# A change to a kernel

A Trainium2 kernel in raw Bass. Each change is traced through the code before it is run; then its result is given, and at the end why.

## The inputs

The reference program's inputs, by name, type and shape:

~~~text
x: float32 [3125, 256]
src: int32 [53125]
dst: int32 [53125]
edge_attr_128: float32 [53125, 128]
L0_gnn_W0: float32 [512, 406]
L0_gnn_b0: float32 [406]
L0_gnn_W1: float32 [406, 323]
L0_gnn_b1: float32 [323]
L0_gnn_W2: float32 [323, 256]
L0_gnn_b2: float32 [256]
L0_gnn_Wg: float32 [128, 256]
L1_gnn_W1: float32 [256, 256]
L1_gnn_b1: float32 [256]
L1_gnn_W2: float32 [256, 256]
L1_gnn_b2: float32 [256]
L2_gnn_W1l: float32 [256, 256]
L2_gnn_b1l: float32 [256]
L2_gnn_W1r: float32 [256, 256]
L2_gnn_W2l: float32 [256, 256]
L2_gnn_b2l: float32 [256]
L2_gnn_W2r: float32 [256, 256]
L2_gnn_W3l: float32 [256, 256]
L2_gnn_b3l: float32 [256]
L2_gnn_W3r: float32 [256, 256]
L3_gnn_W: float32 [256, 256]
L3_gnn_b: float32 [256]
~~~

## The kernel

This version passes the check below. Parts that the changes do not touch are left out, as marked.

~~~python
import math
from contextlib import ExitStack
import concourse.bass as bass
from concourse import mybir
F32 = mybir.dt.float32
F32R = mybir.dt.float32r
BF16 = mybir.dt.bfloat16
I32 = mybir.dt.int32
ALU = mybir.AluOpType
ACT = mybir.ActivationFunctionType
P = 128
NODES = 3125
T = 25
NP = P * T
D = 256
KD = D // P
# ... lines 17 to 19 left out
EP = G * GC * C
# ... lines 21 to 24 left out
LOW = slice(2 * H1R, H1Q)
H2, H2T, H2P = 324, 3, 108
SW = D + 1
MW = D + 2
B = 5
TB = T // B
BW = TB * P
NW = BW // 2
SLOTS = 11
EXACT = 256
OB = 16
ON = G * GC // OB
BK = T * B
RW = D + 4
NST = 544
# ... lines 40 to 46 stand in the diff
    if not (isinstance(value, int) and value <= 0):
        eng.wait_ge(sem, value)
class Chain:
    def __init__(self, eng, sem):
        self.eng, self.sem, self.base, self.n = eng, sem, 0, 0
    def start(self, base):
        self.base, self.n = base, 0
    def link(self, ins):
        self.note(ins)
        self.settle()
    def note(self, ins):
        self.n += 1
        ins.then_inc(self.sem, 1)
# ... lines 60 to 63 left out
def build(nc, xT, x, src_col, dst_col, edge_T, W0, b0, W1, b1, W2b, Wg, gW, gb1, gb2, Wl, bl, Wr, W3, b3, out):
    ctx = ExitStack()
    with ctx:
        def sb(name, shape, dt=F32, c=ctx):
            return c.enter_context(nc.sbuf_tensor(name, shape, dt))
        def sem(name, c=ctx):
            return c.enter_context(nc.semaphore(name))
# ... lines 71 to 79 left out
        bank = ctx.enter_context(nc.psum_tensor("bank", [P, 8 * 512], F32))
        psum = [bank[:, i * 512:(i + 1) * 512] for i in range(8)]
# ... lines 82 to 84 left out
        inv_src = sb("inv_src", [P, T])
        inv_dst = sb("inv_dst", [P, T])
        dinv = sb("dinv", [P, T])
        R_buf = sb("R_buf", [P, T * D])
        R = R_buf[:].rearrange("p (a c) -> p a c", a=T)
        T_buf = sb("T_buf", [P, 2 * KD * BW])
# ... lines 91 to 99 stand in the diff
            def esem(name):
                return sem(name, ec)
            edge_i = esb("edge_i", [P, 2, G * GC], I32)
            meta = esb("meta", [P, G * GC, 4])
            bucket_b = esb("bucket_b", [P, G * GC], BF16)
            p_b, a_b = esb("p_b", [P, G * GC], BF16), esb("a_b", [P, G * GC], BF16)
# ... lines 106 to 113 left out
            with ExitStack() as sc:
                def ssb(name, shape, dt=F32):
                    return sb(name, shape, dt, sc)
                def ssem(name):
                    return sem(name, sc)
                oh_s, oh_d = ssb("oh_s", [P, 4, OB, T], BF16), ssb("oh_d", [P, 4, OB, B], BF16)
                src_b, block_b = (ssb(n, [P, G * GC], BF16) for n in ("src_b", "block_b"))
                found = ssb("found", [T, GC, B])
                spread = ssb("spread", [T, GC, T, B])
                s_spread = ssem("s_spread")
                w0, w0h, w0l = (ssb(n, [P, 2 * KD, H1]) for n in ("w0", "w0h", "w0l"))
                xh, xl = (ssb(n, [P, 3, KD, P]) for n in ("xh", "xl"))
                s_w0h, s_w0l, s_xh, s_xl = (ssem(n) for n in ("s_w0h", "s_w0l", "s_xh", "s_xl"))
                b0_b = ssb("b0_b", [P, H1])
                xt = ssb("xt", [P, TB, KD, P])
                p_out = ssb("p_out", [P, TB, H1])
                q_out = ssb("q_out", [P, TB, H1])
                xf, qf, rf, mf = (ssb(n, [P, 2, G * GC]) for n in ("xf", "qf", "rf", "mf"))
                qi = ssb("qi", [P, 2, G * GC], I32)
                block_f, bucket_f, local = (ssb(n, [P, G * GC]) for n in ("block_f", "bucket_f", "local"))
                iota_s = ssb("iota_s", [P, NST])
                ones_f = ssb("ones_f", [P, P])
                tot4, base4 = ssb("tot4", [P, GC, BK]), ssb("base4", [P, GC, BK])
                tot, full, part, steps_r = (ssb(n, [P, BK]) for n in ("tot", "full", "part", "steps_r"))
                full_i = ssb("full_i", [P, BK], I32)
                totT, stepsT, jumpT = (ssb(n, [P, P]) for n in ("totT", "stepsT", "jumpT"))
                endT = ssb("endT", [P, 1])
                turned = ssb("turned", [P, 5])
# ... lines 142 to 149 stand in the diff
                s_ohv, s_tot = ssem("s_ohv"), ssem("s_tot")
                s_pq, s_pe, s_qe = ssem("s_pq"), ssem("s_pe"), ssem("s_qe")
                s_rows, s_turn, s_cols, s_sums, s_pre = (ssem(n) for n in ("s_rows", "s_turn", "s_cols", "s_sums", "s_pre"))
                s_tab, s_tev, s_base = ssem("s_tab"), ssem("s_tev"), ssem("s_base")
                s_xt = [ssem(f"s_xt{j}") for j in range(TB)]
                s_out = [ssem(f"s_out{j}") for j in range(TB)]
# ... lines 156 to 162 left out
                def _(sp):
# ... lines 164 to 167 left out
                    def load(n, j):
                        sp.dma_start(xt[:, j], xT_v[:, :, n * P:(n + 1) * P]).then_inc(s_xt[j], 16)
                    for j in range(TB):
                        load(j, j)
                    for n in range(T):
# ... lines 173 to 177 left out
                        if n + TB < T:
                            sp.wait_ge(s_xl, n + 1)
                            load(n + TB, j)
# ... lines 181 to 183 left out
                def _(pe):
                    pe.wait_ge(s_w0l, 1)
                    pe.wait_ge(s_cg, 5)
                    def totals(n):
                        pe.wait_ge(s_ohv, n + 1)
                        for slot in (n % 2, 2 + n % 2):
                            for c in range(OB):
                                at = c % GC * B
                                mm = pe.matmul(psum[7][0:T, at:at + B], oh_s[:, slot, c], oh_d[:, slot, c],
                                               start=(n == 0 and slot == 0 and c == 0),
                                               stop=(n == HN - 1 and slot >= 2 and c >= OB - GC),
                                               skip_group_check=True)
                        mm.then_inc(s_tot, 1)
                    def table(k):
                        what, half = k // 2, k % 2
                        wait(pe, s_tev, k)
                        cols = slice(half * NH, (half + 1) * NH)
                        lhs = [ones_f[0:BK - 1, :], jumpT[0:BK, 0:1], sign[0:BK - 1, 0:1]][what]
                        rows, used = (P if what == 0 else 1), (BK if what == 1 else BK - 1)
                        pe.matmul(psum[7][0:rows, 0:NH], lhs, ended[0:used, cols], start=True, stop=True,
                                  skip_group_check=True).then_inc(s_tab, 1)
                    for n in range(T):
# ... lines 206 to 220 left out
                        if n == AT_ROWS:
                            pe.wait_ge(s_spread, 1)
                            pe.matmul(psum[6][:, 0:GC * BK], ones_f[0:T, :], spread[:].rearrange("p c a b -> p (c a b)"),
                                      start=True, stop=True, skip_group_check=True).then_inc(s_tot, 1)
                        if n == AT_COLS:
                            pe.wait_ge(s_rows, 1)
                            pe.transpose(psum[7][0:BK, 0:P], tot[:], ident[:])
                            pe.transpose(psum[7][0:BK, P:2 * P], steps_r[:], ident[:]).then_inc(s_turn, 1)
                        if n == AT_SUMS:
# ... lines 230 to 234 left out
                            pe.matmul(psum[7][:, P:P + BK], stepsT[0:BK, :], upper[0:BK, 0:BK],
                                      start=True, stop=True, skip_group_check=True).then_inc(s_sums, 1)
                        if n >= AT_TAB:
                            if n == AT_TAB:
                                pe.wait_ge(s_pre, 1)
                                pe.matmul(psum[6][:, 0:GC * BK], ident[:], base4[:].rearrange("p c b -> p (c b)"),
                                          start=True, stop=False, skip_group_check=True).then_inc(s_base, 1)
# ... lines 242 to 246 left out
                def _(act):
# ... lines 248 to 253 left out
                    def round_x(n):
# ... lines 255 to 257 left out
                        act.copy(xh[:, n % 3].bitcast(F32R), xt[:, n % TB]).then_inc(s_xh, 1)
                    act.wait_ge(s_w, 32)
                    act.copy(w0h[:].bitcast(F32R), w0[:]).then_inc(s_w0h, 1)
                    round_x(0)
                    round_x(1)
                    for n in range(T):
# ... lines 264 to 268 left out
                        act.copy(p_out[:, j], psum[2 * (n % 3)][:, 0:H1]).then_inc(s_pe, 1)
                        if n == TB:
                            act.wait_ge(s_wl, 7 * 16)
                            act.copy(w1h[:, 0:H1F].bitcast(F32R), w1[:, 0:H1F]).then_inc(s_hi, 1)
                            act.copy(w1h[0:H1Q, H1F].bitcast(F32R), w1[0:H1Q, H1F]).then_inc(s_hi, 1)
                            act.copy(w2h[:].bitcast(F32R), w2[:]).then_inc(s_hi, 1)
                @block.gpsimd
                def _(pool):
                    pool.iota(iota[:], [[1, BW]], base=0, channel_multiplier=0,
# ... lines 278 to 285 left out
                    pool.iota(iota_s[:], [[1, NST]], base=0, channel_multiplier=0,
# ... lines 287 to 292 left out
                                           ).then_inc(s_xl, 1)
                    pool.wait_ge(s_cg, 7)
                    pool.wait_ge(s_xl, T)
                @block.vector
                def _(v):
                    ch = Chain(v, s_cd)
                    v.memset(ones_b[:], 1.0)
# ... lines 300 to 308 stand in the diff
                    ch.note(v.tensor_copy(iota_b[:], iota[:, 0:P]))
                    v.tensor_copy(before_b[:], upper[:])
                    v.tensor_scalar(rest_b[:], upper[:], -1.0, 1.0, ALU.mult, ALU.add)
                    for j, every in enumerate((slice(B - 1, BK - 1, 2 * B), slice(2 * B - 1, BK - 1, 2 * B),
                                               slice(0, BK - 1, 3), slice(1, BK - 1, 3), slice(2, BK - 1, 3))):
                        ch.note(v.tensor_reduce(turned[:, j:j + 1], ident[:, every], mybir.AxisListType.X, ALU.add))
# ... lines 315 to 321 stand in the diff
                    v.wait_ge(s_w0h, 1)
                    v.tensor_tensor(w0l[:].bitcast(F32R), w0[:], w0h[:], ALU.subtract).then_inc(s_w0l, 1)
                    ch.link(v.scalar_tensor_tensor(rf[:], qf[:], -float(T), xf[:], ALU.mult, ALU.add))
                    ch.link(v.tensor_scalar(mf[:], rf[:], float(T), None, ALU.is_ge))
                    ch.link(v.tensor_tensor(qf[:], qf[:], mf[:], ALU.add))
                    ch.link(v.scalar_tensor_tensor(rf[:], mf[:], -float(T), rf[:], ALU.mult, ALU.add))
                    ch.link(v.tensor_scalar(mf[:], rf[:], 0.0, None, ALU.is_lt))
                    ch.link(v.tensor_tensor(qf[:], qf[:], mf[:], ALU.subtract))
                    ch.link(v.scalar_tensor_tensor(rf[:], mf[:], float(T), rf[:], ALU.mult, ALU.add))
# ... lines 331 to 338 left out
                    ch.link(v.tensor_scalar(block_f[:], a_d, float(TB), None, ALU.is_ge))
                    for k in range(2, B):
                        ch.link(v.scalar_tensor_tensor(block_f[:], a_d, float(TB * k), block_f[:], ALU.is_ge, ALU.add))
                    shifted(1)
                    ch.link(v.scalar_tensor_tensor(bucket_f[:], a_s, float(B), block_f[:], ALU.mult, ALU.add))
                    ch.note(v.tensor_copy(src_b[:], a_s))
                    ch.note(v.tensor_copy(block_b[:], block_f[:]))
# ... lines 346 to 349 left out
                    def record():
                        flat_meta = lambda k: meta[:, :, k:k + 1].rearrange("p n o -> p (n o)")
                        ch.note(v.tensor_copy(p_b[:], p_d))
                        ch.note(v.tensor_copy(a_b[:], a_d))
                        ch.note(v.scalar_tensor_tensor(flat_meta(1), bucket_f[:], float(P), p_s, ALU.mult, ALU.add))
                        ch.link(v.scalar_tensor_tensor(local[:], a_d, float(P), p_d, ALU.mult, ALU.add))
                        ch.note(v.scalar_tensor_tensor(flat_meta(2), block_f[:], -float(BW), local[:],
                                                       ALU.mult, ALU.add))
                    def spread_out():
# ... lines 359 to 361 left out
                        v.tensor_tensor(spread[:], found[:].unsqueeze(2).broadcast_to(shape),
                                        ident[0:T, 0:T].unsqueeze(1).unsqueeze(3).broadcast_to(shape), ALU.mult
                                        ).then_inc(s_spread, 1)
                    def weights_low(step):
                        v.wait_ge(s_hi, 3)
                        mid = slice(H1R, 2 * H1R)
# ... lines 368 to 373 left out
                    def bucket_rows():
                        v.wait_ge(s_tot, HN + 1)
                        ch.link(v.tensor_copy(tot4[:].rearrange("p c b -> p (c b)"), psum[6][:, 0:GC * BK]))
                        ch.link(v.tensor_reduce(tot[:], tot4[:].rearrange("p c b -> p b c"),
                                                mybir.AxisListType.X, ALU.add))
                        ch.link(v.tensor_scalar(part[:], tot[:], 1.0 / C, None, ALU.mult))
# ... lines 380 to 385 left out
                    def bucket_columns():
                        v.wait_ge(s_turn, 1)
                        ch.note(v.tensor_copy(totT[0:BK], psum[7][0:BK, 0:P]))
                        ch.link(v.tensor_copy(stepsT[0:BK], psum[7][0:BK, P:2 * P]))
                        v.scalar_tensor_tensor(jumpT[0:BK], stepsT[0:BK], -float(C), totT[0:BK], ALU.mult, ALU.add
                                               ).then_inc(s_cols, 1)
                    def bucket_sums():
                        v.wait_ge(s_sums, 1)
                        ch.link(v.tensor_tensor(endT[0:BK], psum[7][0:BK, 3 * P:3 * P + 1], stepsT[0:BK, 0:1], ALU.add))
                        ch.note(v.tensor_scalar(ended[0:BK], iota_s[0:BK], endT[0:BK], None, ALU.is_ge))
                        ch.link(v.tensor_tensor(ends[0:1, :, 0:B],
                                                psum[7][0:1, P:P + BK].rearrange("p (a b) -> p a b", b=B),
                                                steps_r[0:1].rearrange("p (a b) -> p a b", b=B), ALU.add))
                        ch.note(v.memset(ends[0:1, T - 1, B - 1:B], NST))
                        ch.link(v.tensor_copy(base4[:, 0], psum[7][:, 0:BK]))
# ... lines 401 to 404 left out
                    def table(k):
                        what, half = k // 2, k % 2
                        cols = slice(half * NH, (half + 1) * NH)
                        got = psum[7][0:1, 0:NH]
                        v.wait_ge(s_tab, k + 1)
                        if what == 0:
                            ch.note(v.tensor_tensor(marked[0:1, cols], got, fours[0:1, cols], ALU.mult))
                            v.tensor_scalar(first_key[:, cols], psum[7][:, 0:NH], float(P), None, ALU.mult
                                            ).then_inc(s_tev, 1)
                            ch.settle()
                            at = slice(half * NH // 4, (half + 1) * NH // 4)
                            ch.link(v.tensor_reduce(words_f[0:1, at],
                                                    marked[0:1, cols].rearrange("p (k u) -> p k u", u=4),
                                                    mybir.AxisListType.X, ALU.add))
                            ch.note(v.tensor_copy(turn_words[0:1, at], words_f[0:1, at]))
                        elif what == 1:
                            v.scalar_tensor_tensor(row_f[0:1, cols], iota_s[0:1, cols], float(C), got,
                                                   ALU.mult, ALU.add).then_inc(s_tev, 1)
# ... lines 423 to 435 stand in the diff
                        if 0 <= m < HN:
                            wait(v, s_tot, m - 1)
                            for q in range(2):
                                at = slice((2 * m + q) * OB, (2 * m + q + 1) * OB)
                                for hot, width, of in ((oh_s, T, src_b), (oh_d, B, block_b)):
                                    last = v.tensor_tensor(hot[:, 2 * q + m % 2],
                                                           iota_b[:, 0:width].unsqueeze(1).broadcast_to([P, OB, width]),
                                                           of[:, at].unsqueeze(2).broadcast_to([P, OB, width]),
# ... lines 444 to 468 left out
            gidx = esb("gidx", [P, 2, 2, GC], I32)
            eT = esb("eT", [P, 2, GC * C])
            rows_out = esb("rows_out", [P, 2, GC, RW])
            sidx = esb("sidx", [P, 2, GC], I32)
            in_bucket = esb("in_bucket", [P, 2, GC, BK], BF16)
            in_p = esb("in_p", [P, 2, GC, P], BF16)
            in_a = esb("in_a", [P, 2, GC, T], BF16)
            ranked = esb("ranked", [P, GC, BK])
# ... lines 477 to 482 left out
            s_hot, s_rank, s_took, s_next, s_place = (esem(n) for n in ("s_hot", "s_rank", "s_took", "s_next", "s_place"))
# ... lines 484 to 487 left out
            class Turn:
                def __init__(self, it, a):
                    self.it, self.a = it, a
                def group(self, k):
                    return 2 * self.it + (self.a + k)
# ... lines 493 to 508 left out
            def _(sp):
                sp.dma_start(msgs[EP:EP + P, :], inert[:]).then_inc(s_in, 16)
                def body(t):
                    j, z = t.group(0), t.slot(0)
                    wait(sp, s_L2, (j - 1) * GC)
                    sp.dma_start(eT[:, z], edge_T[:, bass.ds(j * (GC * C), GC * C)]).then_inc(s_eT[z], 16)
# ... lines 515 to 517 left out
            def _(pool):
# ... lines 519 to 528 left out
                def body(t):
                    if t.has(-2) and t.has(1):
                        pool.wait_ge(s_L2, t.group(-2) * GC + 3)
                    if t.has(3):
                        pool.wait_ge(s_idx, t.group(3) + 1)
                        wait(pool, s_add, (t.group(3) - 1) * GC)
                        stand_alone(pool, s_up)
                        for c in range(GC):
                            gather(t, c, p_tab, 0, p_in)
                    if t.has(0):
                        pool.wait_ge(s_L1, H2T * t.group(0) + 1)
                        stand_alone(pool, s_up)
                    if t.has(3):
                        for c in range(GC):
                            gather(t, c, q_tab, 1, q_in)
                    ending = isinstance(t.it, int) and t.group(0) >= G
                    if t.has(-2):
                        pool.wait_ge(s_place, t.group(-2) + 1)
                        if not ending:
                            if t.has(-1):
                                pool.wait_ge(s_L2, t.group(-1) * GC + 1)
                            pool.wait_ge(s_msg, (t.group(-2) + 1) * GC)
                            stand_alone(pool, s_up)
                        for c in range(GC):
                            if ending:
                                pool.wait_ge(s_msg, t.group(-2) * GC + c + 1)
                                stand_alone(pool, s_up)
                            scatter(t, c)
# ... lines 557 to 561 left out
            def _(pe):
# ... lines 563 to 576 left out
                def first(t, m):
# ... lines 578 to 583 left out
                    cols = slice(m * H2P, (m + 1) * H2P)
# ... lines 585 to 606 left out
                def places_before(t):
# ... lines 608 to 610 left out
                    pe.wait_ge(s_hot, j + 1)
                    add_to_ranks(t, before_b).then_inc(s_rank, 1)
                def places_after(t):
# ... lines 614 to 616 left out
                    if t.has(0):
                        pe.wait_ge(s_hot, j + 2)
                    at = isinstance(j, int)
# ... lines 620 to 624 left out
                def body(t):
                    transposes(t, 0)
                    transposes(t, 1)
                    first(t, 0)
                    places_before(t)
                    transposes(t, 2)
                    first(t, 1)
                    transposes(t, 3)
                    second(t, 0)
                    second(t, 1)
                    first(t, 2)
                    second(t, 2)
                    second(t, 3)
                    places_after(t)
                edge_loop(pe, body, -1, 3, G - 1, G + 1)
            @blk.scalar
            def _(act):
# ... lines 642 to 654 left out
                def second_tanh(t, m):
# ... lines 656 to 658 left out
                    rows = H2P - 1 if m == H2T - 1 else H2P
# ... lines 660 to 663 left out
                    act.activation(hidden2h[0:rows, z, m].bitcast(F32R), src, ACT.Tanh,
                                   bias=b1c[0:rows, m:m + 1]).then_inc(s_hi2, 1)
                    act.wait_ge(s_hi2, H2T * j + m + 1)
                    act.activation(src, src, ACT.Tanh, bias=b1c[0:rows, m:m + 1]).then_inc(s_th2, 1)
                def gate_out(t, c):
# ... lines 669 to 673 left out
                    act.copy(gate[:, c], bO[c % 2][:, D:2 * D]).then_inc(s_gt, 1)
                def body(t):
                    first_tanh(t, 0)
                    first_tanh(t, 1)
                    second_tanh(t, 0)
                    first_tanh(t, 2)
                    second_tanh(t, 1)
                    first_tanh(t, 3)
                    gate_out(t, 0)
                    gate_out(t, 1)
                    second_tanh(t, 2)
                    gate_out(t, 2)
                    gate_out(t, 3)
                edge_loop(act, body, -1, 3, G - 1, G + 1)
            @blk.vector
            def _(v):
                ch = Chain(v, s_vc)
                def table_rows(z, g):
                    at = bass.ds(g * GC, GC)
                    v.tensor_copy(gidx[:, z], edge_i[:, :, at]).then_inc(s_idx, 1)
# ... lines 694 to 732 left out
                def one_hots(t):
# ... lines 734 to 736 left out
                    at = bass.ds(j * GC, GC)
# ... lines 738 to 741 left out
                    v.tensor_tensor(in_bucket[:, z], count_to[:, 0:BK].unsqueeze(1).broadcast_to([P, GC, BK]),
                                    bucket_b[:, at].unsqueeze(2).broadcast_to([P, GC, BK]), ALU.is_equal
                                    ).then_inc(s_hot, 1)
                def places(t):
# ... lines 746 to 749 left out
                    v.tensor_tensor(ranked[:], bR[:, 0:GC * BK].rearrange("p (c b) -> p c b", c=GC), in_bucket[:, z],
                                    ALU.mult).then_inc(s_took, 1)
# ... lines 752 to 757 left out
                    v.tensor_copy(rows_out[:, z, :, D:RW], meta[:, bass.ds(j * GC, GC), :]).then_inc(s_place, 1)
                def message(t, c):
# ... lines 760 to 763 left out
                    v.tensor_tensor(rows_out[:, z, c, 0:D], bO[c % 2][:, 0:D], gate[:, c],
                                    ALU.mult).then_inc(s_msg, 1)
                def body(t):
                    one_hots(t)
                    first_low(t, 0)
                    first_low(t, 1)
                    add(t, 0)
                    second_low(t, 0)
                    places(t)
                    first_low(t, 2)
                    add(t, 1)
                    second_low(t, 1)
                    first_low(t, 3)
                    add(t, 2)
                    message(t, 0)
                    message(t, 1)
                    add(t, 3)
                    second_low(t, 2)
                    message(t, 2)
                    message(t, 3)
# ... lines 784 to 800 left out
        S = {n: sem("a_" + n) for n in "w0 wl wt pc g ev gt gh lin u tr xh xl rm h cast cp sq vc v2 vt r".split()}
# ... lines 802 to 804 left out
        KINDS = ["gcn", "sage", "sage", "last"]
        UNITS, EARLY = T, T - TB
        sides = lambda k: (k % 2, 1 - k % 2)
# ... lines 808 to 817 left out
        def add_tile(pe, k, b, i, a, dt):
# ... lines 819 to 826 left out
            mm = pe.matmul(psum[i].rearrange("p (w c) -> p w c", w=2),
                           ring[:, m % SLOTS, i * P:(i + 1) * P].bitcast(dt),
                           parts[sides(k)[0]][:, :, a].bitcast(dt), start=(a == 0), stop=(a == T - 1))
# ... lines 830 to 841 left out
        with ExitStack() as pc:
# ... lines 843 to 846 left out
            HOTS, LOADS = 8, 32
            rows = R_buf[:, 0:RS * RW].rearrange("p (u c) -> p u c", u=RS)
            at_src = psb("at_src", [P, HOTS, P])
            at_dst = psb("at_dst", [P, HOTS, BW], BF16)
            iota_h = psb("iota_h", [P, BW], mybir.dt.float16)
            none = psb("none", [P, CW])
            none_b = psb("none_b", [P, 512], BF16)
            spare = psb("spare", [P, 2, SW])
# ... lines 855 to 858 left out
            minus_one, two = psb("minus_one", [P, 1]), psb("two", [P, 1])
            most = psb("most", [P, 4])
            cells = psb("cells", [P, 2, BW])
            s_row = [psem(f"s_row{u}") for u in range(RS)]
            s_none, s_hot, s_step = (psem(n) for n in ("s_none", "s_hot", "s_step"))
            s_turns, s_cells, s_sums = psem("s_turns"), psem("s_cells"), psem("s_sums")
            s_number, s_y, s_mean = (psem(n) for n in ("s_number", "s_y", "s_mean"))
            s_var, s_std, s_hn, s_xs = (psem(n) for n in ("s_var", "s_std", "s_hn", "s_xs"))
            s_high, s_low, s_unit = (psem(n) for n in ("s_high", "s_low", "s_unit"))
            s_sq, s_deg, s_most, s_turned = (psem(n) for n in ("s_sq", "s_deg", "s_most", "s_turned"))
            s_floor, s_inverse, s_xn = (psem(n) for n in ("s_floor", "s_inverse", "s_xn"))
            s_power, s_error, s_shift = (psem(n) for n in ("s_power", "s_error", "s_shift"))
# ... lines 871 to 877 stand in the diff
                def load(i, u, at):
                    sp.dma_start(rows[:, u], msgs[bass.ds(at, P), :]).then_inc(s_row[u], 16)
                def body(it, first):
                    _, at = nc.values_load_multi_w_load_instructions(
                        step_row[0:1, bass.ds(it * RS, RS)], engines=[sp.engine], min_val=0, max_val=EP,
                        skip_runtime_bounds_check_because="the table is built between 0 and EP")
                    for u in range(RS):
                        if not first:
                            sp.wait_ge(s_step, it * RS + (u - RS + 1))
                        load(it * RS + u, u, at[u])
                body(0, True)
# ... lines 889 to 892 left out
                with sp.Fori(1, NST // RS) as it:
                    body(it, False)
# ... lines 895 to 901 left out
            def _(v):
                v.memset(none_b[:], 0.0).then_inc(s_none, 1)
                v.memset(none[:], 0.0).then_inc(s_none, 1)
                v.memset(minus_one[:], -1.0).then_inc(s_none, 1)
                v.memset(two[:], 2.0).then_inc(s_none, 1)
# ... lines 907 to 910 left out
                v.tensor_reduce(most[:, 0:1], degree[:], mybir.AxisListType.X, ALU.max).then_inc(s_most, 1)
                ch.link(v.tensor_scalar(inv_dst[:], degree[:], 1.0, None, ALU.max))
                ch.note(v.reciprocal(inv_dst[:], inv_dst[:]))
                v.wait_ge(s_sq, 2)
                ch.note(v.reciprocal(dinv[:], dinv[:]))
                v.wait_ge(s_turned, 1)
                ch.link(v.tensor_reduce(most[0:1, 1:2], psum[5][0:1, 0:P], mybir.AxisListType.X, ALU.max))
                ch.link(v.tensor_scalar(most[0:1, 2:3], most[0:1, 1:2], float(EXACT), None, ALU.is_gt))
                v.tensor_copy(many[:], most[0:1, 2:3]).then_inc(s_most, 1)
                v.wait_ge(s_none, 5)
                def body(it, first):
                    _, words = nc.values_load_multi_w_load_instructions(
                        turn_words[0:1, bass.ds(it * (LOADS // 4), LOADS // 4)], engines=[v.engine], min_val=0,
                        max_val=64 * BK, skip_runtime_bounds_check_because="turns before a step and up to three more")
                    for u in range(LOADS):
                        v.wait_ge(s_row[u % RS], 16 * (it * (LOADS // RS) + (u // RS + 1)))
                        wait(v, s_step, it * LOADS + (u - HOTS + 1) if not (first and u < HOTS) else 0)
                        v.tensor_scalar(at_dst[:, u % HOTS], iota_h[:], rows[:, u % RS, D + 2:D + 3], None,
                                        ALU.is_equal)
                        before = (words[u // 4] >> 6) & 127
                        if u % 4:
                            before = before + ((words[u // 4] >> (6 - 2 * (u % 4))) & 3)
                        v.wait_ge(s_turns, before + 1)
                        v.tensor_scalar(at_src[:, u % HOTS], iota[:, 0:P],
                                        first_key[:, bass.ds(it * LOADS + u, 1)], rows[:, u % RS, D + 1:D + 2],
                                        ALU.add, ALU.is_equal).then_inc(s_hot, 1)
                body(0, True)
                with v.Fori(1, NST // LOADS) as it:
                    body(it, False)
            @block.tensor
            def _(pe):
                pe.wait_ge(s_none, 1)
                for k in (0, 1, 2, 3, 4, 6, 7):
                    mm = pe.matmul(psum[k][:, :], none_b[:, 0:P], none_b[:], start=True, stop=False,
                                   skip_group_check=True)
                mm.then_inc(s_turns, 2)
                pe.wait_ge(s_most, 1)
                pe.transpose(psum[5][0:1, 0:P], most[:, 0:1], ident[:]).then_inc(s_turned, 1)
                pe.wait_ge(s_most, 2)
# ... lines 950 to 976 stand in the diff
                            pe.wait_ge(s_low, TB)
                        else:
                            pe.wait_ge(s_high, u + 1)
                            pe.wait_ge(s_low, u + 1)
                        unit(pe, 0, 0, u, dt)
                pe.wait_ge(s_most, 2)
                exact = pe.value_load(many[0:1, 0:1], min_val=0, max_val=1)
# ... lines 984 to 988 left out
            def _(pool):
                pool.tensor_copy(ident_r[:].bitcast(F32R), ident[:]).then_inc(s_unit, 1)
                def body(a, z):
                    pool.wait_ge(s_sums, a + 1)
                    wait(pool, s_floor, a - 1)
                    stand_alone(pool, s_up)
                    pool.tensor_scalar(number[:, z], spare[:, z, D:SW], 1.0, None, ALU.max).then_inc(s_number, 1)
                    pool.wait_ge(s_xn, a + 1)
                    wait(pool, s_hn, a - 1)
                    stand_alone(pool, s_up)
                    pool.tensor_tensor(y[:, z], xin[:, z], spare[:, z, 0:D], ALU.add).then_inc(s_y, 1)
                    pool.wait_ge(s_std, a + 1)
                    wait(pool, s_inverse, a - 1)
                    stand_alone(pool, s_up)
                    pool.tensor_tensor(inverse[:, z], std[:, z], minus_one[:], ALU.pow).then_inc(s_power, 1)
                    pool.wait_ge(s_high, a + 1)
                    stand_alone(pool, s_up)
                    pool.tensor_tensor(flat(low0, a).bitcast(F32R), xs[:, z], flat(high0, a), ALU.subtract
                                       ).then_inc(s_low, 1)
                body(0, 0)
                body(1, 1)
                with pool.Fori(1, T // 2) as h:
                    body(2 * h, 0)
                    body(2 * h + 1, 1)
                body(T - 1, 0)
# ... lines 1014 to 1017 left out
            def _(act):
                def load_x(a, z):
                    act.dma_start(xin[:, z], x_v[:, bass.ds(a, 1)].rearrange("p a c -> p (a c)")).then_inc(s_xin[z], 16)
# ... lines 1021 to 1026 left out
                def weigh(a, z):
# ... lines 1028 to 1030 left out
                    act.copy(inv_src[:, bass.ds(a, 1)], number[:, z])
# ... lines 1032 to 1046 left out
                def normed(a, z):
# ... lines 1048 to 1050 left out
                    act.activation(error[:, z], error[:, z], ACT.Identity, scale=-1.0, bias=two[:]).then_inc(s_error, 1)
# ... lines 1052 to 1058 left out
                def scaled(a, z):
                    d = dinv[:, bass.ds(a, 1)]
# ... lines 1061 to 1064 left out
                def body(a, z):
                    _, end = nc.values_load_multi_w_load_instructions(
                        ends[0:1, bass.ds(a, 1), 0:B].rearrange("p a b -> p (a b)"), engines=[act.engine],
                        min_val=1, max_val=NST, skip_runtime_bounds_check_because="the table is built between 1 and NST")
                    for b in range(B):
                        k = a * B + b
                        w = k % 2
                        act.wait_ge(s_step, end[b] & 1023)
                        wait(act, s_out[w], 16 * (k // 2))
                        at = k % 3 * CW
                        src = bC[:, at:at + CW].rearrange("p (q c) -> p q c", q=2)[:, :, 0:NW]
                        act.copy(cells[:, w].rearrange("p (q c) -> p q c", q=2), src).then_inc(s_cells, 1)
                        act.wait_ge(s_cells, k + 1)
                        act.copy(src, none[:, 0:2 * NW].rearrange("p (q c) -> p q c", q=2)).then_inc(s_turns, 1)
                        act.dma_start(counts_v[b, :, bass.ds(a, 1), :].rearrange("p a c -> p (a c)"), cells[:, w]
                                      ).then_inc(s_out[w], 16)
# ... lines 1081 to 1088 stand in the diff
                            weigh(a - 1, 1 - z)
                        if b == 1:
                            spread(a - 1, 1 - z, a + 1 < T)
                        if b == 2:
                            normed(a - 1, 1 - z)
                        if b == 3:
                            scaled(a - 1, 1 - z)
                for a in range(T):
                    body(a, a % 2)
# ... lines 1098 to 1101 left out
                act.wait_ge(s_sums, T)
                act.wait_ge(s_out[0], 16 * (BK // 2 + 1))
                act.wait_ge(s_out[1], 16 * (BK // 2))
# ... lines 1105 to 1109 left out
        with ExitStack() as ac:
            tile = T_buf[:, 0:TB * D].rearrange("p (i c) -> p i c", i=TB)
            xT_h, xT_l = xT[:, 0:2], xT[:, 2:4]
            bias_r, tmp, aux, aT_row = (T_buf[:, (TB + j) * D:(TB + j + 1) * D] for j in range(4))
# ... lines 1114 to 1116 left out
            by_half = lambda X: X.rearrange("p (k n) -> p k n", k=KD)
# ... lines 1118 to 1122 left out
            Y = lambda k, part, t: parts[sides(k)[1]][:, part, t]
            def at(**steps):
# ... lines 1125 to 1129 left out
            STEADY = {
                "gcn": at(pr=[8, 12, 16, 19, 22], tr=[6, 10, 14, 17, 20], ta=[0, 4, 8, 12, 15], lin=[1, 5, 9, 13, 16]),
                "sage": at(tr=[1, 5, 9, 13, 17], pr=[3, 7, 11, 15, 19]),
                "last": at(tr=[5, 9, 13, 16, 19], pr=[7, 11, 15, 18, 21]),
            }
            OVER = {
                "gcn": at(pr=[7, 10, 13, 16, 19], tr=[5, 8, 11, 14, 17], ta=[0, 3, 6, 9, 12], lin=[1, 4, 7, 10, 13]),
                "sage": at(tr=[0, 3, 6, 9, 12], pr=[2, 5, 8, 11, 14]),
# ... lines 1138 to 1169 left out
            with nc.Block() as block:
                @block.sync
                def _(sp):
# ... lines 1173 to 1187 left out
                def _(pool):
# ... lines 1189 to 1193 left out
                    for k in range(4):
# ... lines 1195 to 1201 left out
                        cols = slice(0, width(k))
                        pool.wait_ge(S["wl"] if k > 0 else S["w0"], [64, 64, 112, 144][k])
                        wait(pool, S["rm"], k * T)
                        pool.tensor_copy(w_h[:, :, cols].bitcast(F32R), w_raw[:, :, cols]).then_inc(S["wt"], 1)
# ... lines 1206 to 1218 left out
                def _(pe):
                    def tile_step(k, b, what, i):
# ... lines 1221 to 1223 left out
                        if what == "ta":
                            pe.wait_ge(S["ev"], n + 1)
                            wait(pe, S["gh"], t)
                            wait(pe, S["xl"], turned["tr"])
# ... lines 1228 to 1239 left out
                        elif what == "tr":
                            pe.wait_ge(S["h"], n + 1)
                            wait(pe, S["xl"], n)
                            wait(pe, S["gh"], turned["ta"])
                            turned["tr"] = n + 1
                            of = tile[:, i] if KINDS[k] == "sage" else own[:, t]
# ... lines 1246 to 1248 left out
                        else:
# ... lines 1250 to 1256 left out
                            to, cols = bY[:, 0:width(k)], slice(0, width(k))
# ... lines 1258 to 1290 left out
                    turned = {}
# ... lines 1292 to 1321 left out
                def _(act):
                    def widened(n, q):
# ... lines 1324 to 1327 left out
                        act.copy(AT_exact[n % 4][:, at_q].bitcast(F32R), turned_b[z][:, at_q]).then_inc(S["gh"], 1)
# ... lines 1329 to 1334 left out
                    def step(k, b, what, i):
                        t = b * TB + i
                        n, r = k * T + t, normed_before(k, t)
                        if what == "g":
                            act.wait_ge(S["gt"], t + 1)
                            wait(act, S["lin"], t)
                            act.copy(aT, by_half(bT)).then_inc(S["gh"], 1)
# ... lines 1342 to 1344 left out
                        elif what == "x":
                            act.wait_ge(S["tr"], n + 1)
                            wait(act, S["rm"], n if k == 0 else n - 1)
                            act.copy(xT_h[:, buf(k, n)].bitcast(F32R), by_half(bT)).then_inc(S["xh"], 1)
                        elif k < 3:
                            act.wait_ge(S["rm"], n + 1)
                            act.copy(Y(k, 0, t).bitcast(F32R), bY[:, 0:D]).then_inc(S["cp"], 1)
                        else:
                            act.wait_ge(S["v2"], t + 1)
                            act.copy(Y(k, 0, t).bitcast(F32R), aux).then_inc(S["cp"], 1)
# ... lines 1355 to 1394 left out
                def _(v):
                    ch = Chain(v, S["vc"])
                    def summed(k, b, i):
# ... lines 1398 to 1411 left out
                        v.scalar_tensor_tensor(tile[:, i], U[:, D:2 * D], inv_dst[:, t:t + 1], tmp,
                                               ALU.mult, ALU.add).then_inc(S["ev"], 1)
# ... lines 1414 to 1416 left out
                    def normed(k, b, i):
# ... lines 1418 to 1440 left out
                        v.tensor_scalar(own[:, t], tmp, mv[:, i, 0:1], rstd[:, i:i + 1],
                                        ALU.subtract, ALU.mult).then_inc(S["h"], 1)
# ... lines 1443 to 1473 left out
                    for n in range(T):
# ... lines 1475 to 1480 left out
                        v.scalar_tensor_tensor(f_tmp[:, z], U[:, D:2 * D], inv_src[:, n:n + 1], f_tmp[:, z],
                                               ALU.mult, ALU.add).then_inc(S["ev"], 1)
# ... lines 1483 to 1492 left out
                        v.tensor_scalar(f_out[:, z], f_tmp[:, z], mv[:, z, 0:1], rstd[:, z:z + 1],
                                        ALU.subtract, ALU.mult).then_inc(S["h"], 1)
# ... lines 1495 to 1537 left out
~~~

## The check

Each version is built for the chip and then run in the instruction-level simulator with its race detector on. The run must end, and the outputs must be finite and agree with the reference within bounds. A version can fail by a data race, a semaphore race, a deadlock, NaN or inf, wrong values, a read of memory that it has not written, or a refusal by the build. The simulator fills memory that was never written with NaN and refuses most reads of bytes that still belong to an earlier tile. The race detector takes semaphore waits and drains, with what follows from them, as order. Queue order serves between TensorE's matmuls and transposes, except in the row-tile case below; on another engine it does not order a compute instruction's write after an earlier compute instruction's read, whatever the distance. It also counts as data races, when nothing orders them, two engines on one PSUM bank and 32-partition quadrant, reads included; two matmuls from different row tiles of one tiling mode into one bank and quadrant; and two Pool instructions in which different Q7 cores both read or both write the same 16 partitions, the cores being counted from each operand's start partition. A wait on an engine's compute instruction covers its earlier compute instructions. Most reads of SBUF or PSUM bytes last written under another tensor's name are refused, padding included.

## Change 1, to the kernel above

~~~diff
--- before.py
+++ after.py
@@ -40,7 +40,7 @@
 NH = NST // 2
 RS = 16
 CW = 2 * 512
-CODES, CODE = 8, 8
+PLACE, SIDE = 1024, 4096
 CELLS = NP * NP
 EPS = 1e-5
 def wait(eng, sem, value):
@@ -91,9 +91,9 @@
         first_key = T_buf[:, BW:BW + NST]
         iota = T_buf[:, 0:BW]
         step_row = T_buf[0:1, BW + NST:BW + 2 * NST].bitcast(I32)
-        step_bits = T_buf[0:1, BW + 2 * NST:BW + 2 * NST + NST // CODES].bitcast(I32)
-        turn_words = T_buf[0:1, BW + 3 * NST - NST // 4:BW + 3 * NST].bitcast(I32)
-        ends = T_buf[0:1, BW + 3 * NST:BW + 3 * NST + BK].bitcast(I32).rearrange("p (a b) -> p a b", b=B)
+        places = T_buf[0:1, BW + 2 * NST:BW + 3 * NST].bitcast(I32)
+        turn_words = T_buf[0:1, BW + 3 * NST:BW + 3 * NST + NST // 4].bitcast(I32)
+        ends = T_buf[0:1, BW + 13 * NST // 4:BW + 13 * NST // 4 + BK].bitcast(I32).rearrange("p (a b) -> p a b", b=B)
         with ExitStack() as ec:
             def esb(name, shape, dt=F32):
                 return sb(name, shape, dt, ec)
@@ -142,8 +142,7 @@
                 sign = ssb("sign", [P, 1])
                 ended = ssb("ended", [P, NST])
                 row_f = ssb("row_f", [1, NST])
-                powers, marked = ssb("powers", [1, NST]), ssb("marked", [1, NST])
-                bits_f = ssb("bits_f", [1, NST // CODES])
+                marked = ssb("marked", [1, NST])
                 fours, words_f = ssb("fours", [1, NST]), ssb("words_f", [1, NST // 4])
                 s_w, s_idx = ssem("s_w"), ssem("s_idx")
                 s_hi, s_cg, s_cd, s_bk = ssem("s_hi"), ssem("s_cg"), ssem("s_cd"), ssem("s_bk")
@@ -300,9 +299,6 @@
                     v.memset(ones_f[:], 1.0)
                     ch.note(v.memset(meta[:], 1.0))
                     ch.note(v.memset(ends[:], 1))
-                    for u in range(CODES):
-                        ch.note(v.memset(powers[:].rearrange("p (k u) -> p k u", u=CODES)[:, :, u:u + 1],
-                                         float(CODE ** u)))
                     for u, weight in enumerate((64 - 16 - 4 - 1, 16, 4, 1)):
                         ch.note(v.memset(fours[:].rearrange("p (k u) -> p k u", u=4)[:, :, u:u + 1], float(weight)))
                     v.wait_ge(s_cg, 5)
@@ -315,7 +311,9 @@
                     v.wait_ge(s_idx, 32)
                     ch.link(v.tensor_copy(xf[:], edge_i[:]))
                     ch.link(v.tensor_tensor(sign[:], turned[:, 0:1], turned[:, 1:2], ALU.subtract))
-                    for j, weight in ((2, 2.0), (3, 2.0), (4, -4.0)):
+                    ch.link(v.scalar_tensor_tensor(sign[:], sign[:], float(SIDE // PLACE), turned[:, 2:3],
+                                                   ALU.mult, ALU.add))
+                    for j, weight in ((3, 1.0), (4, -2.0)):
                         ch.link(v.scalar_tensor_tensor(sign[:], turned[:, j:j + 1], weight, sign[:], ALU.mult, ALU.add))
                     ch.link(v.tensor_scalar(qi[:], xf[:], 1.0 / T, -0.48, ALU.mult, ALU.add))
                     ch.link(v.tensor_copy(qf[:], qi[:]))
@@ -423,13 +421,8 @@
                             v.wait_ge(s_tev, k + 1)
                             v.tensor_scalar(step_row[0:1, cols], row_f[0:1, cols], float(EP), None, ALU.min)
                         else:
-                            v.tensor_tensor(marked[0:1, cols], got, powers[0:1, cols], ALU.mult).then_inc(s_tev, 1)
-                            v.wait_ge(s_tev, k + 1)
-                            at = slice(half * NH // CODES, (half + 1) * NH // CODES)
-                            ch.link(v.tensor_reduce(bits_f[0:1, at],
-                                                    marked[0:1, cols].rearrange("p (k u) -> p k u", u=CODES),
-                                                    mybir.AxisListType.X, ALU.add))
-                            v.tensor_copy(step_bits[0:1, at], bits_f[0:1, at])
+                            v.tensor_scalar(places[0:1, cols], got, 1.0, float(PLACE), ALU.add, ALU.mult
+                                            ).then_inc(s_tev, 1)
                     v.wait_ge(s_cg, 7)
                     for n in range(T):
                         m = n - LATE
@@ -871,7 +864,7 @@
             s_xin = [psem(f"s_xin{z}") for z in range(2)]
             high0, low0 = parts[0][:, 0], parts[0][:, 1]
             s_out = [psem(f"s_out{z}") for z in range(2)]
-            bC, bS = bank[:, 0:3 * CW], bank[:, 3 * CW:4 * CW]
+            bC, bS = bank[:, CW:4 * CW], bank[:, 0:CW]
             block = pc.enter_context(nc.Block())
             @block.sync
             def _(sp):
@@ -950,27 +943,29 @@
                 pe.matmul(psum[5][:, :], none_b[:, 0:P], none_b[:], start=True, stop=False,
                           skip_group_check=True).then_inc(s_turns, 1)
                 pe.wait_ge(s_turns, 3)
-                def body(it):
-                    words = LOADS // CODES
-                    _, bits = nc.values_load_multi_w_load_instructions(
-                        step_bits[0:1, bass.ds(it * words, words)], engines=[pe.engine], min_val=0,
-                        max_val=CODE ** CODES - 1, skip_runtime_bounds_check_because="a word holds CODES codes")
-                    for u in range(LOADS):
-                        i = it * LOADS + u
-                        code = bits[u // CODES] >> (3 * (u % CODES))
-                        at, at_sum = ((code >> 1) & 3) * CW, (code & 1) * 512
-                        pe.wait_ge(s_hot, i + 1)
-                        for half in range(2):
-                            pe.matmul(bank[:, half * 512:half * 512 + 3 * CW + 512][:, bass.ds(at, NW)],
-                                      at_src[:, u % HOTS].bitcast(BF16)[:, 1:2 * P:2],
-                                      at_dst[:, u % HOTS, half * NW:(half + 1) * NW],
-                                      start=False, stop=False, skip_group_check=True)
-                        pe.matmul(bS[:, bass.ds(at_sum, SW)], at_src[:, u % HOTS], rows[:, u % RS, 0:SW],
-                                  start=False, stop=False, skip_group_check=True).then_inc(s_step, 1)
-                with pe.Fori(0, NST // LOADS) as it:
-                    body(it)
+                def load(k):
+                    _, words = nc.values_load_multi_w_load_instructions(
+                        places[0:1, 8 * k:8 * k + 8], engines=[pe.engine], min_val=0, max_val=SIDE + 3 * PLACE,
+                        skip_runtime_bounds_check_because="one of three places and one of two sides")
+                    return words
+                words = load(0)
+                for i in range(NST):
+                    u = i % LOADS
+                    word = words[i % 8]
+                    at, at_sum = word & (3 * PLACE), (word >> 12) * 512
+                    pe.wait_ge(s_hot, i + 1)
+                    for half in range(2):
+                        pe.matmul(bank[:, half * 512:3 * CW + (half + 1) * 512][:, bass.ds(at, NW)],
+                                  at_src[:, u % HOTS].bitcast(BF16)[:, 1:2 * P:2],
+                                  at_dst[:, u % HOTS, half * NW:(half + 1) * NW],
+                                  start=False, stop=False, skip_group_check=True)
+                    pe.matmul(bank[:, bass.ds(at_sum, SW)], at_src[:, u % HOTS], rows[:, u % RS, 0:SW],
+                              start=False, stop=False, skip_group_check=True).then_inc(s_step, 1)
+                    if i % 8 == 7 and i + 1 < NST:
+                        words = load(i // 8 + 1)
                 def ahead(dt):
                     pe.wait_ge(s_turns, BK + 3)
+                    pe.wait_ge(s_sums, T)
                     for u in range(EARLY):
                         if u < TB:
                             pe.wait_ge(s_high, TB)
@@ -1081,8 +1076,9 @@
                         if b == B - 1:
                             wait(act, s_y, a - 1)
                             act.copy(spare[:, z], bS[:, z * 512:z * 512 + SW]).then_inc(s_sums, 1)
-                            act.wait_ge(s_sums, a + 1)
-                            act.copy(bS[:, z * 512:z * 512 + SW], none[:, 0:SW])
+                            if a + 2 < T:
+                                act.wait_ge(s_sums, a + 1)
+                                act.copy(bS[:, z * 512:z * 512 + SW], none[:, 0:SW])
                         if a == 0:
                             continue
                         if b == 0:
~~~

### Trace

1. The hunks in order.
   - (a) `CODES, CODE` go; `PLACE, SIDE = 1024, 4096` come.
   - (b) In `T_buf`, `step_bits` becomes `places`; `turn_words` and `ends` move.
   - (c) `powers` and `bits_f` go; `marked` stays.
   - (d) The eight `powers` memsets on VectorE go.
   - (e) `sign` gets new weights.
   - (f) `table(4)` and `table(5)` write `places` straight from `psum[7]`.
   - (g) `bC` moves to banks 2-7 and `bS` to banks 0-1.
   - (h) The PE step loop is unrolled to 544 steps with 68 loads of 8 words, and `ahead` gains a wait on `s_sums`.
   - (i) ACT clears `bS` only if `a + 2 < T`.

2. Layout of `T_buf`, 2*2*640 = 2560 words per partition. `iota` is 0:640, `first_key` 640:1184, `step_row` 1184:1728, `places` 640+1088 = 1728 to 640+1632 = 2272, `turn_words` 2272:2408. `ends` starts at 640 + 7072//4 = 640+1768 = 2408 and ends at 2533. Nothing overlaps and 2533 ≤ 2560. `ends[:]` is memset to 1 at the start, then all 125 words are written in `bucket_sums`; `turn_words` is written in halves of 68, which fills 136. `places` is written in halves of 272, which fills 544. All are views of the one tensor `T_buf`, so no name changes under the bytes. Lines 855 to 858 could hold other users of `T_buf`; they are left out.

3. Name clash. Does `def places(t)` in the edge block shadow the new buffer? It sits inside that block's `def _(v)`, so it is local there. The first block's `table` and the later PE function both close over the name in `build`. The PE's `def load(k)` is likewise local to its function.

4. Removed notes. The `powers` memsets were `ch.note`s on `s_cd`, and `Chain` counts its own increments. The settle before `sign` still covers `turned`, since `ch.link(v.tensor_copy(xf[:], edge_i[:]))` settles all earlier notes. Whether another engine waits for a fixed `s_cd` value is in left-out lines; no printed line does so.

5. Weights. `turned[:, 0]` marks buckets 4, 14, ...; column 1 marks 9, 19, ...; columns 2, 3, 4 mark residues 0, 1, 2 mod 3. The new `sign` is 4*(t0 - t1) + t2, then + t3, then - 2*t4. Each instruction is linked, so each reads a settled `sign`. With k buckets ended:
   - k=0: got 0.
   - k=1: 1.
   - k=2: 2.
   - k=3: 0.
   - k=5: place 2 plus side 4, got 6.
   - k=10: bucket 9 takes the side back to 0, place 1, got 1.
   - k=124: the side has been raised 12 times and lowered 12 times, so 0; place 124%3 = 1.

   Hence got = k%3 + 4*((k//5)%2). These are small integers, exact in fp32.

6. Written words. `v.tensor_scalar(places[0:1, cols], got, 1.0, float(PLACE), ALU.add, ALU.mult)` gives (got+1)*1024: the place field is 1, 2 or 3 times 1024, the side is 4096. The maximum is 7*1024 = 7168 = `SIDE + 3 * PLACE`. Place 3 plus side 0 is 3072, so no carry reaches bit 12. The operands are one PSUM input and two immediates on VectorE with an SBUF I32 output, which is legal.

7. Handshake around `psum[7]`. `pe.table(k)` does `wait(pe, s_tev, k)`; the matmul gives `s_tab` k+1, VectorE waits for that, and the increment is now on the instruction that reads `got`. For k=4 the increment takes `s_tev` to 5, which lets `table(5)` overwrite the bank after the read is complete. Each k adds one, as before. The dropped `v.wait_ge(s_tev, k + 1)` protected only the read of `marked`, which is no longer made here. The `places` write carries its own increment; its reader is in a later block, as the reader of `step_bits` was.

8. Decoding on PE. `word & (3 * PLACE)` is 1024, 2048 or 3072, and `(word >> 12) * 512` is 0 or 512. The matmul output `bank[:, half * 512:3 * CW + (half + 1) * 512]` is 3584 wide for both halves, and 3072+320 = 3392 fits. For half 0 the absolute columns start at 1024, 2048, 3072 (banks 2, 4, 6); for half 1 at 1536, 2560, 3584 (banks 3, 5, 7). 320 columns stay in a bank. Sums land at 0:257 or 512:769, banks 0 and 1. ACT reads `bC` at `k % 3 * CW`, thus absolute 1024 + 1024*(k%3), and `bS` at `z * 512` with z = a%2. Both agree with step 5. Would the builder bound the `&` at 3072? The operand itself is the constant bound of an AND; any looser rule is unseen.

9. Loading trips. i=0..7 use `load(0)`, words 0:8. At i=7 `load(1)` takes 8:16. At i=271 `load(34)` takes 272:280. At i=535 `load(67)` takes 536:544. At i=543, i+1 < NST is false. `words[i % 8]` always matches. About 8 values are live at a reload, half the number that SP loads at once; ACT's unrolled 25 bodies load 125 in all, so reuse of registers over many Python-unrolled loads is already needed there. `at_src` uses u % 8 with u = i % 32, the same slots as VectorE; the row slot u % 16 also agrees. `s_hot` i+1 and `s_step` reach 544 as before.

10. Initial zeroing. The first group zeroes 0-4, 6 and 7 with `start=True`. Bank 5 holds the transpose, read by VectorE before `s_most` 2; PE waits for that, zeroes 5 and waits for `s_turns` 3 before the steps. Bank 5 is now in place 1 rather than place 2. Does bucket 1 start too early? All steps follow that wait, so no. The zero matmuls cover all 512 columns, leaving `has_written` set, and the Trainium skill's PSUM page says ACT writes leave those bits alone, so later `start=False` matmuls add onto ACT's zeros.

11. Steady reuse. VectorE holds bucket k until `s_turns` ≥ k+1, that is 3 + (k-2), so buckets 0..k-3 are cleared: place k%3 is free. For sums, group a+2 starts at k = 5a+10 and needs clears through bucket 5a+7; ACT's `bS` clear of group a follows bucket 5a+4 and precedes 5a+5, and a wait on a later ACT instruction covers it. While ACT reads bank z, PE writes bank 1-z. No bank is shared.

12. Shortened clears. a=22 clears bank 0 for group 24. For a=23 and a=24 nobody accumulates later: padding steps have k=124, group 24, and `ends` of the last bucket is `NST`, so ACT reads after all 544 steps. Does another ACT instruction need the skipped `s_sums` wait? The printed readers of `spare` are on Pool behind `pool.wait_ge(s_sums, a + 1)`, and ACT still waits `s_sums` ≥ T at the end. The bodies of `weigh` and `spread` are partly left out.

13. Hand-over to `ahead`. Units write `psum[i]`; with TB tiles these are banks 0-4, now including both `bS` banks. `s_turns` ≥ 128 = 3+125 covers the `bC` clears, but the last `bS` read follows the 125th clear. Is it a collision on bank 0? `pe.wait_ge(s_sums, T)` needs the 25th copy out of `bS`, and no clear follows for a=24, so ACT's last access to bank 0 or 1 is complete. Bank 1's last read is the 24th, covered as well. Stale sums there are overwritten because `add_tile` uses `start=(a == 0)`.

14. Can this new wait deadlock? The 25th increment needs ACT in body 24, which waits `s_y` ≥ 23, `s_step` 544 and output DMAs. All PE steps are issued before `ahead`, and Pool's `s_y` chain depends on ACT work that precedes it in the printed order. No cycle appears.

15. Weighing. The riskiest new access is the units' write to banks 0 and 1 after ACT's last sum copy; `pe.wait_ge(s_sums, T)` together with `if a + 2 < T` closes it. The encoding, layout and banks agree at first, middle and last trips. What remains is builder behaviour over the unrolled loads, the bound of the AND, and unseen users of `T_buf` or `s_cd`. The forecast is a pass.

Verdict before the run: it passes the check (chance of passing: 84 in 100).

### Result

The version passed the check. It also gave the right result on a Trainium2 chip.

## Why change 1 passed

A near version failed with a data race:

~~~text
PsumBankConflict: PSUM bank conflict (core 0): PE WRITE(bank) and the earlier Activation READ(bank) both use PSUM bank 0, partitions 0-31, and nothing orders them: the earlier instruction is Activation instruction #2695 and engine PE is only synchronized with Activation instructions through #2693.
Prior Instruction I-22181 : ACT TensorCopy wait:S[s_y]>=23 out=[dt.float32@spare_set:[[514, 128], [1, 257]]] in=[dt.float32@bank_set:[[4096, 128], [1, 257]]]  update:S[s_sums]++1
[cut]
~~~

From that version to this one:

~~~diff
--- before.py
+++ after.py
@@ -966,4 +966,5 @@
                 def ahead(dt):
                     pe.wait_ge(s_turns, BK + 3)
+                    pe.wait_ge(s_sums, T)
                     for u in range(EARLY):
                         if u < TB:
@@ -1076,6 +1077,7 @@
                             wait(act, s_y, a - 1)
                             act.copy(spare[:, z], bS[:, z * 512:z * 512 + SW]).then_inc(s_sums, 1)
-                            act.wait_ge(s_sums, a + 1)
-                            act.copy(bS[:, z * 512:z * 512 + SW], none[:, 0:SW])
+                            if a + 2 < T:
+                                act.wait_ge(s_sums, a + 1)
+                                act.copy(bS[:, z * 512:z * 512 + SW], none[:, 0:SW])
                         if a == 0:
                             continue
~~~

`ahead` lets PE start the unit matmuls into `psum[i]`, banks 0 to 4, and `bS` now occupies banks 0 and 1. The easiest break is between PE's first such write and ACT's last access to `bS`.

Besides the `s_high` and `s_low` waits, which ask for a count of 20 at most, PE in the near version waited in `ahead` for `pe.wait_ge(s_turns, BK + 3)`, which is 128, reached by the 125th `bC` clear. The named ACT read waits for `s_y` ≥ 23, so it is the a = 24 copy out of `bS`, z = 0, bank 0. It comes after that clear; the message has PE synchronized only through #2693, while the read is #2695.

`pe.wait_ge(s_sums, T)` covers the 25th copy. That alone would leave the old a = 24 clear, which followed the increment and also touched bank 0. `if a + 2 < T` removes it. That the wait without the guard fails is not run. No group follows that needs the clear, and `start=(a == 0)` overwrites old sums.

The old `bS` lay in banks 6 and 7, outside the units' banks, which protected it in the kernel before the change. The deciding rule, two engines on one bank and quadrant need an order, is in the message, and the Trainium skill's PSUM page says such overlap is a hardware error.

The trace in hindsight. The forecast was right. Step 13 decided it: it named the last `bS` read after the 125th `bC` clear, then closed it with the `s_sums` wait and the absent a = 24 clear, the pair the near version lacks. Recounted: 2533 of 2560 words, 7168, 3392 within 3584, 68 loads, 128 turns. Step 9's remark on register reuse was a guess about the builder. Steps 2, 4 and 12 leaned partly on left-out lines, and step 8 left the bound of the AND open. The pass settles that the build accepts the unrolled loads and the AND bound, and the checker found no clash from `T_buf` or `s_cd`.

To carry over. When a PSUM accumulator moves to banks that the next phase writes, list the other engine's last read and last clear of those banks. Check that the next phase's wait covers both, since a semaphore raised by the read does not cover a clear issued after it.
